# A change to a kernel

A Trainium2 kernel in raw Bass. Each change is traced through the code before it is run; then its result is given, and at the end why.

## The inputs

From the reference program:

~~~python
kernel_name = 'mk_flamingo_gated_d1_seqx_r2_6e1307'
~~~

The reference program's inputs, by name, type and shape:

~~~text
x: float32 [4, 1024, 2048]
ctx_4096: float32 [4, 64, 2048]
g_xattn: float32 [1]
g_ffn: float32 [1]
L0_xattn_Wq: float32 [2048, 2048]
L0_xattn_bq: float32 [2048]
L0_xattn_Wk: float32 [2048, 2048]
L0_xattn_bk: float32 [2048]
L0_ffn_Wq: float32 [64, 2048]
L0_ffn_Wr: float32 [48, 64]
L0_ffn_aux_keys: float32 [512, 64]
L0_ffn_aux_values: float32 [512, 2048]
L0_ffn_Wvd: float32 [128, 2048]
L0_ffn_Wvu: float32 [2048, 128]
L0_ffn_Wu1: float32 [512, 2048]
L0_ffn_bu1: float32 [512]
L0_ffn_Wu2: float32 [1, 512]
L0_ffn_bu2: float32 [1]
L0_ffn_gate_w1: float32 []
L0_ffn_gate_bias: float32 []
L0_ffn_log_rel: float32 [512]
~~~

## The kernel

This version passes the check below. Parts that the changes do not touch are left out, as marked.

~~~python
from contextlib import ExitStack
import concourse.bass as bass
from concourse import mybir
P = 128
D = 2048
KC = D // P
BATCH, SEQ, NCTX = 4, 1024, 64
TILES = BATCH * SEQ // P
PAIRS = TILES // 2
CR = BATCH * NCTX
HU = 512
BOT, RDIM, NSLOT, VB, TOPK = 64, 48, 512, 128, 8
QN = 512
QUADS, LANES = 4, 32
WQ_RING = 3
GROUPS = KC // 4
# ... lines 17 to 34 left out
def f32(ap):
    return ap.bitcast(F32)
def past(engine, sem, n):
    if not (isinstance(n, int) and n <= 0):
        engine.wait_ge(sem, n)
# ... lines 40 to 44 left out
def at(t, i):
    return t[:, bass.ds(i, 1), :].rearrange("p o n -> p (o n)")
class Memory:
    def __init__(self, nc, ctx, tag):
        self.nc, self.ctx, self.tag = nc, ctx, tag
    def sb(self, name, shape, dt=F32):
        return self.ctx.enter_context(self.nc.sbuf_tensor(f"{self.tag}_{name}", shape, dt))
    def ps(self, name, shape=(P, QN), dt=F32):
        return self.ctx.enter_context(self.nc.psum_tensor(f"{self.tag}_{name}", list(shape), dt))
    def sem(self, name):
        return self.ctx.enter_context(self.nc.semaphore(f"{self.tag}_{name}"))
def transpose_group(pe, bank, src, g, ident, rows=P, spread=False):
    for k in range(4):
        c = 4 * g + k
# ... lines 59 to 64 stand in the diff
        rows, T, ctxT, KT = keep["rows"], keep["T"], keep["ctxT"], keep["KT"]
        ident, ones, bias = keep["ident"], keep["ones"], keep["bias_cols"]
        crow = [keep["cent"][:, r * KC // 2:(r + 1) * KC // 2, :].rearrange("p c n -> p (c n)").bitcast(F32)
                for r in range(2)]
        raw = m.sb("bias_rows", [2 * KC, P])
        stats = [m.sb(f"stats{r}", [P, 4, 6]) for r in range(2)]
        mv = [m.sb(f"mv{r}", [P, 2]) for r in range(2)]
        diag = [m.sb(f"diag{r}", [P, P]) for r in range(2)]
        kf = [m.sb(f"key_f32_{u}", [P, CR]) for u in range(2)]
# ... lines 74 to 82 stand in the diff
        rows_in = [m.sem(f"rows_in{u}") for u in range(2)]
        wq_summed, wq_mean = m.sem("wq_summed"), m.sem("wq_mean")
        turned, hi_done, lo_done = m.sem("turned"), m.sem("hi_done"), m.sem("lo_done")
# ... lines 86 to 108 stand in the diff
                    sp.wait_ge(turned, C + GROUPS * (2 * j + u - 1))
                    load(sp, 2 * j + u, u)
            load_wq(sp, io, keep, 0)
            for u in range(2):
                sp.wait_ge(turned, C + GROUPS * (KC + u - 1))
                load_wq(sp, io, keep, u + 1)
        @block.gpsimd
        def _(pool):
            pool.memset(ident[:], 0.0).then_inc(ident_zero, 1)
            pool.memset(ones[:], 1.0).then_inc(ident_done, 1)
            pool.wait_ge(ident_zero, 1)
            pool.affine_select(out=ident[:], in_=ident[:], compare_op=ALU.not_equal, fill=1.0, base=0,
# ... lines 121 to 143 stand in the diff
                    if not first:
                        pe.wait_ge(biased, n - 1)
                    for g in range(GROUPS):
                        pe.wait_ge(lo_done, C + GROUPS * n + g + 1)
                        for c in range(4 * g, 4 * g + 4):
                            ins = split_product(pe, kp[u][:, 0:CR], (T[u][0][:, c, :], T[u][1][:, c, :]),
# ... lines 150 to 167 stand in the diff
        def ctx_part(n, part):
            r, g = n // GROUPS, n % GROUPS
# ... lines 170 to 176 stand in the diff
                                   bank[g][:].rearrange("p (k n) -> p k n", k=4),
                                   ACT.Copy).then_inc(hi_done, 1)
            def key_parts(n, u):
# ... lines 180 to 189 stand in the diff
                        act.wait_ge(wq_mean, 1)
                        wq_high(act, keep, 0).then_inc(next_hi, 1)
            for n in range(C):
# ... lines 193 to 207 stand in the diff
                    dve.tensor_tensor(T[u][1][:, 4 * g:4 * g + 4, :],
                                      bank[g][:].rearrange("p (k n) -> p k n", k=4),
                                      f32(T[u][0][:, 4 * g:4 * g + 4, :]), ALU.subtract).then_inc(lo_done, 1)
            def key_parts(n, u):
                dve.wait_ge(product, n + 1)
                dve.tensor_scalar(kf[u][:], kp[u][:, 0:CR], bias[:, bass.ds(n, 1)], None,
                                  ALU.add).then_inc(biased, 1)
                dve.drain()
                dve.scalar_tensor_tensor(dot[:], kf[u][:], bias[:, bass.ds(KC + n, 1)], dot[:],
                                         ALU.mult, ALU.add).then_inc(dot_done, 1)
                dve.wait_ge(key_hi, n + 1)
                hi = f32(KT[0][:, bass.ds(n, 1), :]).rearrange("p o n -> p (o n)")
                dve.tensor_tensor(KT[1][:, bass.ds(n, 1), :].rearrange("p o n -> p (o n)"), kf[u][:], hi,
                                  ALU.subtract)
            def body(j, last=False):
# ... lines 223 to 228 stand in the diff
                        wq_negative_mean(dve, keep, 0).then_inc(wq_mean, 1)
# ... lines 230 to 242 stand in the diff
                dve.drain()
# ... lines 244 to 257 stand in the diff
                              ATT_SCALE, None, ALU.mult)
def wq_slot(n):
    return (2, 0, 1)[n % WQ_RING]
def load_wq(sp, io, keep, n):
    sp.dma_start(keep["rows"][wq_slot(n)][:], io["Wq"][n * P:(n + 1) * P, :]).then_inc(keep["wq_in"][n % WQ_RING], 16)
def wq_sum(act, keep, n):
    rows = keep["rows"][wq_slot(n)]
    act.wait_ge(keep["wq_in"][n % WQ_RING], 16 * (n // WQ_RING + 1))
    return act.activation(rows[:], rows[:], ACT.Copy, accum_out=keep["wq_sum"][:, n:n + 1])
def wq_negative_mean(dve, keep, n):
    return dve.tensor_scalar(keep["wq_nmean"][:, n:n + 1], keep["wq_sum"][:, n:n + 1], -1.0 / D, None, ALU.mult)
def wq_high(act, keep, n):
    return act.activation(keep["T"][n % 2][0][:].rearrange("p c x -> p (c x)"), keep["rows"][wq_slot(n)][:],
                          ACT.Identity, bias=keep["wq_nmean"][:, n:n + 1])
def wq_low(dve, keep, n):
    hi, lo = (t[:].rearrange("p c x -> p (c x)") for t in keep["T"][n % 2])
    return dve.scalar_tensor_tensor(lo, keep["rows"][wq_slot(n)][:], keep["wq_nmean"][:, n:n + 1], f32(hi),
                                    ALU.add, ALU.subtract)
def score_weights_block(nc, io, scr, keep):
    with ExitStack() as ctx:
        m = Memory(nc, ctx, "sw")
# ... lines 279 to 285 stand in the diff
        out_hi, out_lo = m.sem("out_hi"), m.sem("out_lo")
        block = ctx.enter_context(nc.Block())
        HALVES = [slice(h * KC // 2, (h + 1) * KC // 2) for h in range(2)]
        @block.sync
        def _(sp):
            load_ffn(sp, io, rows, keep["ffn_in"], 0)
            for n in range(WQ_RING, KC):
                if n > WQ_RING:
                    sp.wait_ge(lo_done, n - WQ_RING)
                load_wq(sp, io, keep, n)
            for n in range(1, FFN_RING):
                sp.wait_ge(lo_done, KC - FFN_RING + n)
                load_ffn(sp, io, rows, keep["ffn_in"], n)
            for k in range(KC // 4):
                sp.wait_ge(out_lo, 2 * k + 2)
                for part in range(2):
                    sp.dma_start(scr["mt"][part].rearrange("(c p) n -> p c n", p=P)[:, 4 * k:4 * k + 4, :],
                                 f32(out[part][:, 4 * k:4 * k + 4, :])).then_inc(keep["mt_out"], 16)
# ... lines 304 to 312 stand in the diff
                    pool.dma_start(scr["cent"][part].rearrange("(p c) n -> p c n", c=KC)[:, HALVES[h], :],
                                   f32(ctxT[part][:, HALVES[h], :])).then_inc(keep["cent_out"], 16)
        @block.scalar
        def _(act):
            def row_sum(n):
                wq_sum(act, keep, n).then_inc(row_summed, 1)
            def weights_hi(n):
                act.wait_ge(row_mean, n)
                if n > 1:
                    act.wait_ge(used, n - 1)
                wq_high(act, keep, n).then_inc(hi_done, 1)
            row_sum(1)
            for n in range(1, KC):
# ... lines 326 to 328 left out
                if n == 6:
                    act.wait_ge(summed, 1)
                if n in (6, 7):
                    act.activation(ctxT[0][:, HALVES[n - 6], :], cent[:, HALVES[n - 6], :],
                                   ACT.Copy).then_inc(cent_hi, 1)
            for b in range(KC // 2):
                act.wait_ge(product, b + 1)
                act.activation(out[0][:, 2 * b:2 * b + 2, :], bank[b][:].rearrange("p (c n) -> p c n", c=2),
                               ACT.Copy).then_inc(out_hi, 1)
        @block.vector
        def _(dve):
# ... lines 340 to 342 left out
            def weights_lo(n):
                dve.wait_ge(hi_done, n)
                wq_low(dve, keep, n).then_inc(lo_done, 1)
            row_mean_of(1)
            for n in range(1, KC):
# ... lines 348 to 350 left out
                if n in (6, 7):
                    dve.wait_ge(cent_hi, n - 5)
                    dve.tensor_tensor(ctxT[1][:, HALVES[n - 6], :], cent[:, HALVES[n - 6], :],
                                      f32(ctxT[0][:, HALVES[n - 6], :]), ALU.subtract).then_inc(cent_lo, 1)
            for b in range(KC // 2):
                dve.wait_ge(out_hi, b + 1)
                dve.tensor_tensor(out[1][:, 2 * b:2 * b + 2, :], bank[b][:].rearrange("p (c n) -> p c n", c=2),
                                  f32(out[0][:, 2 * b:2 * b + 2, :]), ALU.subtract).then_inc(out_lo, 1)
        @block.tensor
        def _(pe):
            def step(n, u, first=False, last=False):
                hi, lo = T[u]
                if not first:
                    pe.wait_ge(lo_done, n)
                for c in range(KC):
# ... lines 366 to 368 left out
                    if last and c % 2 == 1:
                        ins.then_inc(product, 1)
# ... lines 371 to 388 left out
def load_ffn(sp, io, rows, sems, n):
    (src, r), u = ffn_jobs(io)[n], ffn_buffer(n)
# ... lines 391 to 393 left out
    else:
        sp.dma_start(rows[u][0:r, :], src).then_inc(sems[u], 16)
def ffn_block(nc, io, scr, keep):
    with ExitStack() as ctx:
        m = Memory(nc, ctx, "fw")
        ident, W = keep["ident"], keep["weights"]
        rows = keep["rows"]
# ... lines 401 to 411 left out
        bank = [m.ps(f"bank{i}") for i in range(GROUPS)]
        ps_av, ps_small, ps_rk, ps_g = m.ps("av"), m.ps("small"), m.ps("rk"), m.ps("g")
        rows_in = keep["ffn_in"]
        small_in, late_in, wvu_stored = m.sem("small_in"), m.sem("late_in"), m.sem("wvu_stored")
        turned, hi_done, lo_done = m.sem("turned"), m.sem("hi_done"), m.sem("lo_done")
        product, av_out, av_turned, av_kept = m.sem("product"), m.sem("av_out"), m.sem("av_turned"), m.sem("av_kept")
        keys_turned, keys_out, wr_turned, wr_out = (m.sem("keys_turned"), m.sem("keys_out"),
                                                    m.sem("wr_turned"), m.sem("wr_out"))
        wr2_done, ak2_done = m.sem("wr2_done"), m.sem("ak2_done")
        rk_ready, rk_out, g_ready = m.sem("rk_ready"), m.sem("rk_out"), m.sem("g_ready")
        slot_f32, slot_hi = m.sem("slot_f32"), m.sem("slot_hi")
        rs1, rs2, q2s = keep["rs1"], keep["rs2"], keep["q2s"]
        row_sum, row_nmean = m.sb("row_sum", [P, 1]), m.sb("row_nmean", [P, 1])
        centred = m.sem("centred")
        block = ctx.enter_context(nc.Block())
# ... lines 427 to 432 left out
        jobs = [(r, dst) for (_, r), dst in zip(ffn_jobs(io), targets)]
        @block.sync
        def _(sp):
            sp.dma_start(wr[:], io["Wr"]).then_inc(small_in, 16)
            sp.dma_start(ak[:], io["aux_keys"].rearrange("(t p) b -> p t b", p=P)).then_inc(small_in, 16)
            for half in range(2):
                sp.dma_start(logr[BOT:BOT + 2, half * NSLOT:(half + 1) * NSLOT],
                             io["log_rel"].rearrange("(a n) -> a n", a=1).broadcast_to([2, NSLOT])
                             ).then_inc(small_in, 16)
            for n in range(FFN_RING, len(jobs)):
                sp.wait_ge(turned, GROUPS * (n - FFN_RING + 1))
                load_ffn(sp, io, rows, rows_in, n)
            for n in ("bu1", "wu2"):
                sp.dma_start(keep[n][:], io[n].rearrange("(a n) -> a n", a=1).broadcast_to([P, HU])
# ... lines 447 to 456 stand in the diff
            def turn_values(k):
                pe.wait_ge(av_out, k + 1)
                if k:
                    pe.wait_ge(av_kept, k)
                for t in range(2):
                    ins = pe.transpose(ps_rk[:, t * P:(t + 1) * P], avT[:, t * P:(t + 1) * P], ident[:])
                ins.then_inc(av_turned, 1)
            for n, (r, _) in enumerate(jobs):
                if n in CENTRED_JOBS:
                    pe.wait_ge(centred, CENTRED_JOBS.index(n) + 1)
                else:
                    pe.wait_ge(rows_in[ffn_buffer(n)], 16 * (n // FFN_RING + 1))
                for g in range(GROUPS):
                    if n:
                        pe.wait_ge(lo_done, GROUPS * (n - 1) + g + 1)
                    transpose_group(pe, bank[g], rows[ffn_buffer(n)], g, ident, r,
                                    n in CENTRED_JOBS).then_inc(turned, 1)
                if n in PRODUCTS:
                    pe.wait_ge(lo_done, GROUPS * n)
# ... lines 476 to 478 left out
                    ins.then_inc(product, 1)
                if n - 1 in PRODUCTS:
                    turn_values(PRODUCTS.index(n - 1))
                if n == 2:
                    pe.wait_ge(small_in, 16 * 4)
                    for t in range(4):
                        ins = pe.transpose(ps_small[0:BOT, t * P:(t + 1) * P], ak[:, t, :], ident[:])
                    ins.then_inc(keys_turned, 1)
                    pe.transpose(ps_g[0:BOT, 0:RDIM], wr[:], ident[0:RDIM, 0:RDIM]).then_inc(wr_turned, 1)
# ... lines 488 to 502 left out
        def _(act):
            def centre(n):
                own, r = rows[ffn_buffer(n)], jobs[n][0]
                act.wait_ge(rows_in[ffn_buffer(n)], 16 * (n // FFN_RING + 1))
                act.activation(own[0:r, :], own[0:r, :], ACT.Copy, accum_out=row_sum[0:r, :])
                act.drain()
                act.activation(row_nmean[0:r, :], row_sum[0:r, :], ACT.Copy, scale=-1.0 / D)
                act.drain()
                act.activation(own[0:r, :], own[0:r, :], ACT.Identity,
                               bias=row_nmean[0:r, 0:1]).then_inc(centred, 1)
            for n, (r, dst) in enumerate(jobs):
# ... lines 514 to 519 left out
                if n == 6:
                    act.wait_ge(product, 1)
                if n == 8:
                    act.wait_ge(product, 2)
                for g in range(GROUPS):
                    act.wait_ge(turned, GROUPS * n + g + 1)
                    act.activation(dst[0][:, 4 * g:4 * g + 4, :],
                                   bank[g][:, 0:4 * r].rearrange("p (k n) -> p k n", k=4),
                                   ACT.Copy).then_inc(hi_done, 1)
                if n == 2:
                    act.wait_ge(small_in, 16 * 4)
                    act.activation(wr2[:, 0:BOT], wr[:], ACT.Copy)
                    act.activation(wr2[:, BOT:2 * BOT], wr[:], ACT.Copy).then_inc(wr2_done, 1)
                    act.activation(ak2[:, :, 0:BOT], ak[:], ACT.Copy, scale=0.125)
                    act.activation(ak2[:, :, BOT:2 * BOT], ak[:], ACT.Copy, scale=0.125).then_inc(ak2_done, 1)
                if n == 7:
# ... lines 536 to 538 left out
                    act.activation(rs2[BOT:BOT + 2, :], logr[BOT:BOT + 2, :], ACT.Copy).then_inc(slot_hi, 1)
        @block.vector
        def _(dve):
            dve.memset(q2s[BOT:BOT + 2, :].bitcast(F32), 1.0)
            for n, (r, dst) in enumerate(jobs):
                if n == CENTRED_JOBS[0]:
                    dve.wait_ge(keep["mt_out"], MT_STORED)
                for g in range(GROUPS):
                    turned_group = bank[g][:, 0:4 * r].rearrange("p (k n) -> p k n", k=4)
                    if n == WVU:
                        dve.wait_ge(turned, GROUPS * n + g + 1)
                        dve.tensor_copy(wvuT[:, 4 * g:4 * g + 4, :], turned_group).then_inc(lo_done, 1)
                    else:
                        dve.wait_ge(hi_done, high_parts(n) + g + 1)
                        dve.tensor_tensor(dst[1][:, 4 * g:4 * g + 4, :], turned_group,
                                          f32(dst[0][:, 4 * g:4 * g + 4, :]), ALU.subtract).then_inc(lo_done, 1)
                if n in PRODUCTS:
                    dve.wait_ge(product, PRODUCTS.index(n) + 1)
# ... lines 557 to 575 left out
                if n == 7:
                    dve.wait_ge(slot_hi, 1)
                    dve.tensor_tensor(rs2[0:BOT, 0:NSLOT], gate2[0:BOT, :], f32(rs1[0:BOT, 0:NSLOT]), ALU.subtract)
                    dve.tensor_tensor(rs2[0:BOT, NSLOT:2 * NSLOT], akT8[0:BOT, :],
                                      f32(rs1[0:BOT, NSLOT:2 * NSLOT]), ALU.subtract)
                    dve.tensor_tensor(rs2[BOT:BOT + 1, :], logr[BOT:BOT + 1, :], f32(rs2[BOT:BOT + 1, :]),
                                      ALU.subtract)
            dve.wait_ge(late_in, 32)
            dve.tensor_scalar(keep["wu2"][:], keep["wu2"][:], 0.5, None, ALU.mult)
# ... lines 585 to 595 stand in the diff
def join_batch_b(sp, scr, done, part, k):
    sp.dma_start(scr["b"][part, :, :, :, k, :],
                 scr[("mt", "cent")[k]][part].rearrange("(p c) (b n) -> p c b n", c=KC, n=NCTX)).then_inc(done, 16)
def load_joined_b(sp, scr, keep, b):
    for part in range(2):
        sp.dma_start(f32(keep["bw"][part][:, :, 0:2 * NCTX]),
                     scr["b"][part, :, :, bass.ds(b, 1), :, :].rearrange("p c o k n -> p c (o k n)")
                     ).then_inc(keep["b_in"], 16)
def load_ctx(sp, scr, keep, b):
    for half in range(2):
        sp.dma_start(f32(keep["ctx_out"][1][half * NCTX:(half + 1) * NCTX, b % 2, :]),
                     scr["ctx"][b * NCTX:(b + 1) * NCTX, :]).then_inc(keep["ctx_in"][b % 2], 16)
def context_high(act, keep, done, b):
    hi, raw = keep["ctx_out"]
    act.wait_ge(keep["ctx_in"][b % 2], 32 * (b // 2 + 1))
    act.activation(hi[:, b % 2, :], f32(raw[:, b % 2, :]), ACT.Copy).then_inc(done, 1)
def context_low(engine, keep, high_done, done, b):
    hi, raw = keep["ctx_out"]
    engine.wait_ge(high_done, b + 1)
    engine.tensor_tensor(raw[:, b % 2, :], f32(raw[:, b % 2, :]), f32(hi[:, b % 2, :]),
                         ALU.subtract).then_inc(done, 1)
def load_batch_b(sp, scr, keep, b):
    for part in range(2):
        for k, name in enumerate(("mt", "cent")):
            sp.dma_start(f32(keep["bw"][part][:, :, k * NCTX:(k + 1) * NCTX]),
                         scr[name][part].rearrange("(p c) n -> p c n", c=KC)[:, :, bass.ds(b * NCTX, NCTX)]
                         ).then_inc(keep["b_in"], 16)
def token_block(nc, io, scr, keep):
    with ExitStack() as ctx:
        m = Memory(nc, ctx, "tk")
        ident = keep["ident"]
        bw, wu, rs1, rs2, av = keep["bw"], keep["wu"], keep["rs1"], keep["rs2"], keep["av"]
        blocks, plain = keep["blocks"], keep["plain"]
# ... lines 629 to 651 left out
        bank = [m.ps(f"bank{i}") for i in range(2)]
        psA, psB = m.ps("hidden_sum"), [m.ps(f"b_sum{u}") for u in range(2)]
        psR, psS, psM = m.ps("router"), m.ps("slots"), m.ps("small")
        cT, tgx = keep["ctxT"], keep["tgx"]
# ... lines 656 to 660 left out
        S = {n: m.sem(n) for n in (
            "cw_product", "cw_padded", "cw_scaled", "cw_high", "cw_low", "cw_stored", "cw_in", "joined", "turned", "x_hi",
            "x_lo", "b_sum", "c_sum",
            "row_sum", "mean", "squares", "rstd1", "neg_scores", "exp", "att", "att_turned", "att_hi", "att_lo",
# ... lines 665 to 669 left out
        mean, var, rstd, learned = (keep["stats"][:, :, k] for k in range(4))
        v = {n: hw[:, k * TILES:(k + 1) * TILES] for k, n in enumerate(names)}
        total, rowsum, half_bu2 = (hw[:, len(names) * TILES + k:len(names) * TILES + k + 1] for k in range(3))
        ps_total = psA
        b_in = keep["b_in"]
        block = ctx.enter_context(nc.Block())
        G = GROUPS
        def load_batch_cw(sp, b):
            for half in range(2):
                sp.dma_start(f32(cw1[half * NCTX:(half + 1) * NCTX, :]),
                             scr["cw"][0, bass.ds(b * NCTX, NCTX), :]).then_inc(S["cw_in"], 16)
# ... lines 681 to 687 stand in the diff
        def _(sp):
            sp.wait_ge(keep["mt_out"], MT_STORED)
            sp.wait_ge(keep["cent_out"], 16 * 4)
            load_batch_b(sp, scr, keep, 0)
            for r in range(2):
                sp.wait_ge(S["cw_low"], r + 1)
                for part, src in ((0, f32(cw_hi[r])), (1, cw_lo[r])):
                    sp.dma_start(scr["cw"][part, r * P:(r + 1) * P, :], src).then_inc(S["cw_stored"], 16)
# ... lines 696 to 698 left out
            for t in range(1, 8):
                load_tile(sp, t)
                if 1 < t < 6:
                    join_batch_b(sp, scr, S["joined"], *divmod(t - 2, 2))
            sp.wait_ge(S["cw_stored"], 64)
            sp.wait_ge(S["joined"], 64)
            with sp.Fori(1, BATCH) as b:
# ... lines 706 to 713 left out
            sp.wait_ge(S["turned"], G * TILES)
# ... lines 715 to 725 left out
        def _(pe):
# ... lines 727 to 738 left out
            def late_query(t):
                pe.wait_ge(S["query"], t + 1)
                past(pe, S["z_out"], t - 1)
                pe.transpose(q_turned_ps, q2, ident[:]).then_inc(S["q_turned"], 1)
# ... lines 743 to 756 left out
            def late_z(t, last=False):
                pe.wait_ge(S["w_out"], t + 1)
                pe.wait_ge(S["q_hi"], t + 1 if last else t + 2)
                pe.wait_ge(S["q_lo"], t + 1 if last else t + 2)
# ... lines 761 to 763 left out
            def tile(t, u, late=True, late_z_too=True, first=False, second=False, j=None):
# ... lines 765 to 785 left out
                pe.transpose(att_turned_ps, att2[u], ident[:]).then_inc(S["att_turned"], 1)
# ... lines 787 to 826 left out
        def _(act):
            def x_hi(t, u, g):
                act.wait_ge(S["turned"], G * t + g + 1)
                act.activation(xT[u][0][:, 4 * g:4 * g + 4, :], bank[g % 2][:].rearrange("p (k n) -> p k n", k=4),
                               ACT.Copy).then_inc(S["x_hi"], 1)
# ... lines 832 to 838 left out
            def late_q_hi(t):
# ... lines 840 to 842 left out
                act.activation(q2s[0:BOT, :], q_turned_ps[0:BOT, :], ACT.Copy).then_inc(S["q_hi"], 1)
            def att_hi(t):
                act.wait_ge(S["att_turned"], t + 1)
                act.activation(attS[:], att_turned_ps, ACT.Copy).then_inc(S["att_hi"], 1)
# ... lines 847 to 849 left out
            def late_w_out(t):
                act.wait_ge(S["w_turned"], t + 1)
                past(act, S["z_sum"], t)
                act.activation(wT, psR[:], ACT.Copy).then_inc(S["w_out"], 1)
# ... lines 854 to 856 left out
            def row_sum(t, u):
                act.wait_ge(keep["plain_in"], 16 * t + 16)
                act.activation(plain[:], plain[:], ACT.Copy, accum_out=rsum[u][:]).then_inc(S["row_sum"], 1)
            def squares(t, u):
                act.wait_ge(S["mean"], t + 1)
# ... lines 862 to 885 left out
            def context_hi(r):
                act.wait_ge(S["cw_scaled"], r + 1)
                act.activation(cw_hi[r], cw[r], ACT.Copy).then_inc(S["cw_high"], 1)
# ... lines 889 to 917 left out
            act.activation(keep["wvu_out"][0], f32(keep["wvu_out"][1]), ACT.Copy).then_inc(keep["wvu_hi"], 1)
# ... lines 919 to 921 left out
        def _(pool):
            def power(out, in_, tmp):
                pool.tensor_tensor(tmp, in_, keep["eps"][:], ALU.add)
                pool.drain()
                return pool.tensor_tensor(out, tmp, keep["minus_half"][:], ALU.pow)
            def first_mean(t, u):
                pool.wait_ge(S["row_sum"], t + 1)
                pool.tensor_tensor(mv[u][:, 0:1], rsum[u][:], keep["inv_d"][:], ALU.mult).then_inc(S["mean"], 1)
            def first_rstd(t, u):
                pool.wait_ge(S["squares"], t + 1)
                pool.tensor_tensor(mv[u][:, 1:2], rsq[u][:], keep["inv_d"][:], ALU.mult)
                pool.drain()
                power(rstd1[u][:], mv[u][:, 1:2], ve1[:]).then_inc(S["rstd1"], 1)
            def late(t, u):
                pool.drain()
# ... lines 937 to 953 left out
            pool.drain()
            pool.memset(keep["inv_d"][:], 1.0 / D)
            pool.drain()
            pool.memset(f32(cw2[NCTX:P, :]), 0.0).then_inc(S["cw_padded"], 1)
            pool.drain()
            pool.memset(keep["eps"][:], EPS).then_inc(S["kept_stats"], 1)
            pool.drain()
# ... lines 961 to 984 left out
        def _(dve):
            def turn_x(t, g):
                dve.transpose(bank[g % 2][:].rearrange("p (c k j) -> p c k j", c=4, j=LANES),
                              blocks[:].rearrange("p (k i c) -> p c k i", k=P // LANES, c=KC)[:, 4 * g:4 * g + 4]
                              ).then_inc(S["turned"], 1)
            def turn_ready(t):
                dve.wait_ge(keep["blocks_in"], 16 * QUADS * (t + 1))
            def x_lo(t, u, g):
                dve.wait_ge(S["x_hi"], G * t + g + 1)
                dve.tensor_tensor(xT[u][1][:, 4 * g:4 * g + 4, :], bank[g % 2][:].rearrange("p (k n) -> p k n", k=4),
                                  f32(xT[u][0][:, 4 * g:4 * g + 4, :]), ALU.subtract).then_inc(S["x_lo"], 1)
            def soft_scores(t, u, batch):
# ... lines 997 to 999 left out
                dve.drain()
# ... lines 1001 to 1003 left out
                dve.drain()
                dve.tensor_reduce(neg_max[:], neg_s, AX.X, ALU.min).then_inc(S["neg_scores"], 1)
            def soft_att(t, u, first):
                dve.wait_ge(S["exp"], t + 1)
                dve.reciprocal(einv[:], esum[:])
                dve.drain()
# ... lines 1010 to 1018 left out
            def late_stats(t, u, batch, first):
# ... lines 1020 to 1022 left out
                dve.tensor_tensor_reduce(junk, psB[u][:, NCTX:2 * NCTX], att2[u][:, 0:NCTX],
                                         keep["cov_scale"][:, 0:1], mvk[u][:, 1:2],
                                         ALU.mult, ALU.add, st2[u][:, 1:2]).then_inc(S["var1"], 1)
                dve.scalar_tensor_tensor(junk2, att2[u][:, 0:NCTX], 1.0, at(keep["mu_scaled"], batch),
                                         ALU.mult, ALU.mult, accum_out=shift[:])
                dve.drain()
                dve.tensor_tensor(st2[u][:, 0:1], shift[:], mvk[u][:, 0:1], ALU.add)
            def late_scale(t, u):
# ... lines 1031 to 1036 left out
                dve.scalar_tensor_tensor(hid[:, UA:HU], psA[:, 0:UB], st2[u][:, 2:3], keep["bu1"][:, UA:HU], ALU.mult,
                                         ALU.add).then_inc(S["hidden"], 1)
            def late_q_lo(t):
                dve.wait_ge(S["q_hi"], t + 1)
                dve.tensor_tensor(qS[BOT:P, :], q_turned_ps[BOT:P, :], f32(qS[BOT:P, :]),
                                  ALU.subtract).then_inc(S["q_lo"], 1)
            def late_poly(t):
                dve.wait_ge(S["square"], t + 1)
                dve.tensor_scalar(act1, act1, 0.044715, 1.0, ALU.mult, ALU.add).then_inc(S["poly"], 1)
            def late_slots(t):
# ... lines 1047 to 1049 left out
                dve.drain()
                dve.match_replace(picked, top8[:], psR[:], PICKED)
                dve.drain()
                dve.tensor_scalar(picked, picked, PICKED, OUT_OF_RANGE, ALU.is_lt, ALU.mult)
                dve.drain()
                dve.tensor_tensor_reduce(ws, psS[:], picked, 1.0, -3.0e38, ALU.add, ALU.max, wmax[:])
                dve.drain()
# ... lines 1057 to 1062 left out
            def late_z(t):
                dve.wait_ge(S["slot_exp"], t + 1)
                dve.reciprocal(winv[:], wsum[:])
                dve.drain()
# ... lines 1067 to 1069 left out
            def gates():
                def op(f, *args, **kw):
                    ins = f(*args, **kw)
                    dve.drain()
# ... lines 1074 to 1079 left out
                dve.tensor_scalar(v["one_plus"], v["ratio"], 1.0, None, ALU.add).then_inc(S["ready"], 1)
                context_low(dve, keep, keep["ctx_hi"], keep["ctx_lo"], 0)
                dve.drain()
# ... lines 1083 to 1090 left out
                dve.tensor_reduce(rowsum, v["log"], AX.X, ALU.add).then_inc(S["log_summed"], 1)
# ... lines 1092 to 1101 left out
                dve.tensor_scalar(v["u"], v["u"], keep["w1"][:, 0:1], keep["gb"][:, 0:1], ALU.mult,
                                  ALU.add).then_inc(S["squashed"], 1)
                dve.wait_ge(keep["wvu_hi"], 1)
                dve.tensor_tensor(keep["wvu_out"][1], f32(keep["wvu_out"][1]), f32(keep["wvu_out"][0]),
                                  ALU.subtract).then_inc(keep["wvu_lo"], 1)
# ... lines 1107 to 1116 left out
            def tile(t, u, j, late=True, late_z_too=True, last=False, first=False, second=False):
# ... lines 1118 to 1140 left out
                if first:
                    x_lo(t + 1, 1 - u, 0)
                    x_lo(t + 1, 1 - u, 1)
                    dve.drain()
# ... lines 1145 to 1165 left out
            def context_lo(r):
                dve.wait_ge(S["cw_high"], r + 1)
                dve.tensor_tensor(cw_lo[r], cw[r], f32(cw_hi[r]), ALU.subtract).then_inc(S["cw_low"], 1)
# ... lines 1169 to 1175 left out
            for g in range(G):
                x_lo(0, 0, g)
                if g < 2:
                    dve.drain()
# ... lines 1180 to 1201 left out
def output_block(nc, io, scr, keep):
    with ExitStack() as ctx:
        m = Memory(nc, ctx, "ob")
        ident = keep["ident"]
# ... lines 1206 to 1214 left out
        stored = [m.sem(f"stored{s}") for s in range(RING)]
        S = {n: m.sem(n) for n in ("scaled", "turned", "hi", "lo", "affine", "summed", "added")}
# ... lines 1217 to 1220 left out
        def _(sp):
            for s in (RING - 2, RING - 1):
                load_x(sp, io, x, x_in, s, s)
            for t in range(RING, TILES):
                b, k = divmod(t, PER_BATCH)
                if k == PER_BATCH - 1 and b + 1 < BATCH:
                    sp.wait_ge(S["summed"], 4 * PER_BATCH * b)
# ... lines 1228 to 1231 left out
        def _(pe):
            def turn(t, u):
                pe.wait_ge(S["scaled"], t + 1)
                pe.transpose(turn_ps[u][:, 0:P], az[u][:, 0:P], ident[:])
                pe.transpose(turn_ps[u][:, P:2 * P], az[u][:, P:2 * P], ident[:]).then_inc(S["turned"], 1)
            def chunk(t, u, n, b):
# ... lines 1238 to 1242 left out
                split_product(pe, po[n][:], (azT[u][:, P:2 * P], zl[u]), (wvu[0][:, cols], wvu[1][:, cols]),
                              False, True).then_inc(S["summed"], 1)
# ... lines 1245 to 1255 left out
        def _(act):
            def hi(t, u):
                act.wait_ge(S["turned"], t + 1)
                act.activation(azT[u], turn_ps[u][:, 0:2 * P], ACT.Copy).then_inc(S["hi"], 1)
# ... lines 1260 to 1279 left out
        def _(dve):
# ... lines 1281 to 1286 left out
            def lo(t, u):
# ... lines 1288 to 1290 left out
                dve.tensor_tensor(zl[u], turn_ps[u][:, P:2 * P], f32(azT[u][:, P:2 * P]),
                                  ALU.subtract).then_inc(S["lo"], 1)
            def add(t, s, n):
                dve.wait_ge(S["summed"], 4 * t + n + 1)
# ... lines 1295 to 1297 left out
                dve.tensor_tensor(x[s][:, cols], x[s][:, cols], po[n][:], ALU.add).then_inc(S["added"], 1)
            scale(0, 0)
            lo(0, 0)
            for t in range(TILES):
# ... lines 1302 to 1309 left out
                add(t, s, 3)
                b, k = divmod(t, PER_BATCH)
                if k == 5 and b + 1 < BATCH:
                    context_low(dve, keep, keep["ctx_hi"], keep["ctx_lo"], b + 1)
def gated_cross_attention_and_memory(nc, io):
    scr = {
        "mt": nc.dram_tensor("scratch_mt", [2, D, CR], F32).ap(),
        "cent": nc.dram_tensor("scratch_centred", [2, D, CR], F32).ap(),
        "b": nc.dram_tensor("scratch_b", [2, P, KC, BATCH, 2, NCTX], F32).ap(),
        "cw": nc.dram_tensor("scratch_cw", [2, CR, CWN], F32).ap(),
        "ctx": nc.dram_tensor("scratch_ctx", [CR, D], F32).ap(),
        "wvu": nc.dram_tensor("scratch_wvu", [P, D], F32).ap(),
    }
    with ExitStack() as outer:
        m = Memory(nc, outer, "k")
        keep = {
            "ident": m.sb("ident", [P, P]), "ones": m.sb("ones", [P, P]),
# ... lines 1327 to 1330 left out
            "rows": [m.sb(f"rows{u}", [P, D]) for u in range(FFN_RING)],
            "Z": [m.sb(f"turned{i}", [P, KC * CR], F32R) for i in range(2)],
        }
        way_out = m.sb("way_out", [P, 2 * CWN], F32R)
        keep["out_rows"] = keep["rows"][2:] + keep["rows"][:2]
        keep["blocks"], keep["plain"] = keep["rows"][2:]
        keep["cw_hi"] = [way_out[:, r * CWN:(r + 1) * CWN] for r in range(2)]
        keep["ctxT"] = [z[:].rearrange("p (c n) -> p c n", n=CR) for z in keep["Z"]]
        for n in ("tgx", "tgf", "w1", "gb", "bu2", "minus_half", "inv_d", "eps", "cov_scale"):
            keep[n] = m.sb(n, [P, 1])
        for n in ("f_x", "f_0", "f_att", "f_z"):
            keep[n] = m.sb(n, [P, TILES])
        for n in ("ctx_hi", "ctx_lo", "ctx_stored", "cent_out", "b_in", "wvu_in", "wvu_hi", "wvu_lo",
                  "mt_out", "blocks_in", "plain_in"):
            keep[n] = m.sem(n)
        for n, count in (("wq_in", WQ_RING), ("ffn_in", FFN_RING), ("ctx_in", 2),
                         ("out_x_in", OUT_RING)):
            keep[n] = [m.sem(f"{n}{i}") for i in range(count)]
# ... lines 1349 to 1354 stand in the diff
            keep["mt_low"] = m.sb("mt_low", [P, KC, CR], F32R)
            keep["KT"].append(m.sb("KT1", [P, KC, CR], F32R))
            keep["T"][0].append(m.sb("T01", [P, KC, P], F32R))
            keep["T"][1] += [m.sb(f"T1{i}", [P, KC, P], F32R) for i in range(2)]
            keep["wq_sum"], keep["wq_nmean"] = m.sb("wq_sum", [P, KC]), m.sb("wq_nmean", [P, KC])
            keys_block(nc, io, scr, keep)
            score_weights_block(nc, io, scr, keep)
        with ExitStack() as second:
            own = keep["out_rows"] if "out_rows" in keep else keep["rows"]
# ... lines 1364 to 1371 left out
            W = keep["weights"] = [m.sb(f"weights{i}", [P, KC * (BW + UB)], F32R) for i in range(2)]
# ... lines 1373 to 1386 left out
_INS = {"x": "x", "ctx_4096": "ctx", "g_xattn": "g_xattn", "g_ffn": "g_ffn", "L0_xattn_Wq": "Wq",
        "L0_xattn_bq": "bq", "L0_xattn_Wk": "Wk", "L0_xattn_bk": "bk", "L0_ffn_Wq": "fWq", "L0_ffn_Wr": "Wr",
# ... lines 1389 to 1392 left out
_SHAPES = {"x": (BATCH * SEQ, D), "ctx": (CR, D), "g_xattn": (1, 1), "g_ffn": (1, 1), "bu2": (1, 1),
# ... lines 1394 to 1400 left out
    arrays, io = {}, {}
# ... lines 1402 to 1406 left out
        io[short] = nc.dram_tensor(f"in_{short}_dram", a.shape, _mybir.dt.from_np(a.dtype), kind="ExternalInput").ap()
# ... lines 1408 to 1411 left out
~~~

## The check

Each version is built for the chip and then run in the instruction-level simulator with its race detector on. The run must end, and the outputs must be finite and agree with the reference within bounds. A version can fail by a data race, a semaphore race, a deadlock, NaN or inf, wrong values, a read of memory that it has not written, or a refusal by the build. The simulator fills memory that was never written with NaN and refuses most reads of bytes that still belong to an earlier tile.

## Change 1, to the kernel above

~~~diff
--- before.py
+++ after.py
@@ -59,6 +59,14 @@
         part = slice(c, D, KC) if spread else slice(c * P, (c + 1) * P)
         ins = pe.transpose(bank[:, k * rows:(k + 1) * rows], src[0:rows, part], ident[0:rows, 0:rows])
     return ins
+def load_in_blocks(sp, src, n, dst, done):
+    view = src.rearrange("(t k j) (q f) -> t q j k f", k=P // LANES, j=LANES, q=QUADS)
+    for q in range(QUADS):
+        sp.dma_start(dst[q * LANES:(q + 1) * LANES, :].rearrange("j (k f) -> j k f", f=QN),
+                     view[bass.ds(n, 1), q].rearrange("o j k f -> (o j) k f")).then_inc(done, 16)
+def turn_blocks(dve, bank, src, g):
+    return dve.transpose(bank[:].rearrange("p (c k j) -> p c k j", c=4, j=LANES),
+                         src[:].rearrange("p (k c i) -> p c k i", k=P // LANES, i=LANES)[:, 4 * g:4 * g + 4])
 def keys_block(nc, io, scr, keep):
     with ExitStack() as ctx:
         m = Memory(nc, ctx, "ky")
@@ -74,9 +82,11 @@
         dot = m.sb("bq_dot", [P, CR])
         bank = [m.ps(f"bank{i}") for i in range(GROUPS)]
         kp = [m.ps(f"keys{u}") for u in range(2)]
+        plain_ps = m.ps("plain")
         ps_small = m.ps("small")
         ps_row, ps_mu, ps_bias = ps_small[:, 0:CR], ps_small[:, CR:2 * CR], ps_small[:, 0:2 * KC]
-        quarters_in, rest_in = m.sem("quarters_in"), m.sem("rest_in")
+        blocks_in = [m.sem(f"blocks_in{r}") for r in range(2)]
+        crow_in, plain_turned, plain_out = m.sem("crow_in"), m.sem("plain_turned"), m.sem("plain_out")
         small_in, ident_zero, ident_done = m.sem("small_in"), m.sem("ident_zero"), m.sem("ident_done")
         diag_done, mu_ready, bias_turned = m.sem("diag_done"), m.sem("mu_ready"), m.sem("bias_turned")
         gates_ready, next_hi = m.sem("gates_ready"), m.sem("next_hi")
@@ -86,23 +96,23 @@
         product, biased, key_hi = m.sem("product"), m.sem("biased"), m.sem("key_hi")
         dot_done, row_done = m.sem("dot_done"), m.sem("row_done")
         block = ctx.enter_context(nc.Block())
-        wk = io["Wk"].rearrange("(t p) d -> t p d", p=P)
         C = 2 * GROUPS
         def load(sp, n, u):
-            sp.dma_start(rows[u][:], wk[bass.ds(n, 1)].rearrange("o p d -> p (o d)")).then_inc(rows_in[u], 16)
+            load_in_blocks(sp, io["Wk"], n, rows[u], rows_in[u])
         @block.sync
         def _(sp):
-            for g in range(GROUPS):
-                sp.dma_start(crow[0][:, g * QN:(g + 1) * QN],
-                             io["ctx"][0:P, g * QN:(g + 1) * QN]).then_inc(quarters_in, 16)
-            sp.dma_start(crow[1], io["ctx"][P:2 * P, :]).then_inc(rest_in, 16)
-            load(sp, 0, 0)
+            for r in range(2):
+                load_in_blocks(sp, io["ctx"], r, rows[2 + r], blocks_in[r])
+                if r == 0:
+                    load(sp, 0, 0)
+            load(sp, 1, 1)
             sp.dma_start(raw[0:KC, :], io["bk"].rearrange("(c p) -> c p", p=P)).then_inc(small_in, 16)
             sp.dma_start(raw[KC:2 * KC, :], io["bq"].rearrange("(c p) -> c p", p=P)).then_inc(small_in, 16)
             for dst, src in (("tgx", "g_xattn"), ("tgf", "g_ffn"), ("w1", "gate_w1"), ("gb", "gate_bias"),
                              ("bu2", "bu2")):
                 sp.dma_start(keep[dst][:], io[src].broadcast_to([P, 1])).then_inc(small_in, 16)
-            load(sp, 1, 1)
+            for r in range(2):
+                sp.dma_start(crow[r], io["ctx"][r * P:(r + 1) * P, :]).then_inc(crow_in, 16)
             sp.dma_start(scr["ctx"], io["ctx"]).then_inc(keep["ctx_stored"], 16)
             with sp.Fori(1, KC // 2) as j:
                 for u in range(2):
@@ -121,23 +131,10 @@
                                pattern=[[-1, P]], channel_multiplier=1).then_inc(ident_done, 1)
         @block.tensor
         def _(pe):
-            pe.wait_ge(ident_done, 2)
-            for n in range(C):
-                if n == 0:
-                    pe.wait_ge(quarters_in, 16 * GROUPS)
-                if n == GROUPS:
-                    pe.wait_ge(rest_in, 16)
-                if n >= GROUPS:
-                    pe.wait_ge(lo_done, n - GROUPS + 1)
-                transpose_group(pe, bank[n % GROUPS], crow[n // GROUPS], n % GROUPS, ident,
-                                spread=True).then_inc(turned, 1)
-            for g in range(GROUPS):
-                if g == 0:
-                    pe.wait_ge(rows_in[0], 16)
-                pe.wait_ge(lo_done, C + g - GROUPS + 1)
-                transpose_group(pe, bank[g], rows[0], g, ident, spread=True).then_inc(turned, 1)
-            pe.wait_ge(small_in, 16 * 7)
-            pe.transpose(ps_bias[:, 0:2 * KC], raw[:], ident[0:2 * KC, 0:2 * KC]).then_inc(bias_turned, 1)
+            def plain_turn(n):
+                if n:
+                    pe.wait_ge(plain_out, n)
+                transpose_group(pe, plain_ps, crow[n // GROUPS], n % GROUPS, ident, spread=True).then_inc(plain_turned, 1)
             def body(j, first=False, last=False):
                 for u in range(2):
                     n = 2 * j + u
@@ -150,18 +147,19 @@
                                                 (ctxT[0][:, c, :], ctxT[1][:, c, :]), c == 0, c == KC - 1)
                         if g == GROUPS - 1:
                             ins.then_inc(product, 1)
-                        if last and u == 1:
-                            continue
-                        if g == 0:
-                            pe.wait_ge(rows_in[1 - u], 16 * (j + 1 + u))
-                        transpose_group(pe, bank[g], rows[1 - u], g, ident, spread=True).then_inc(turned, 1)
+                        if last:
+                            plain_turn(GROUPS * u + g)
+            pe.wait_ge(ident_done, 2)
+            pe.wait_ge(small_in, 16 * 7)
+            pe.transpose(ps_bias[:, 0:2 * KC], raw[:], ident[0:2 * KC, 0:2 * KC]).then_inc(bias_turned, 1)
             body(0, first=True)
+            with pe.Fori(1, KC // 2 - 1) as j:
+                body(j)
             pe.wait_ge(diag_done, 2)
             for r in range(2):
                 ins = pe.matmul(ps_mu[:, r * P:(r + 1) * P], ones[:], diag[r][:], start=True, stop=True)
             ins.then_inc(mu_ready, 1)
-            with pe.Fori(1, KC // 2 - 1) as j:
-                body(j)
+            pe.wait_ge(crow_in, 32)
             body(KC // 2 - 1, last=True)
             pe.wait_ge(dot_done, KC)
             pe.matmul(ps_row[:, 0:CR], ones[:], dot[:], start=True, stop=True).then_inc(row_done, 1)
@@ -170,7 +168,14 @@
             return ctxT[part][:, 4 * g:4 * g + 4, r * P:(r + 1) * P]
         @block.scalar
         def _(act):
-            def parts_hi(n, u):
+            def plain_copy(n):
+                act.wait_ge(plain_turned, n + 1)
+                r, g = divmod(n, GROUPS)
+                act.activation(keep["ctx_plain"][:, 4 * g:4 * g + 4, r * P:(r + 1) * P],
+                               plain_ps[:].rearrange("p (k n) -> p k n", k=4), ACT.Copy).then_inc(plain_out, 1)
+            def parts_hi(n, u, first=False):
+                if not first:
+                    act.wait_ge(product, n - 1)
                 for g in range(GROUPS):
                     act.wait_ge(turned, C + GROUPS * n + g + 1)
                     act.activation(T[u][0][:, 4 * g:4 * g + 4, :],
@@ -180,10 +185,13 @@
                 act.wait_ge(biased, n + 1)
                 act.activation(KT[0][:, bass.ds(n, 1), :].rearrange("p o n -> p (o n)"), kf[u][:],
                                ACT.Copy).then_inc(key_hi, 1)
-            def body(j, last=False):
+            def body(j, first=False, last=False):
                 for u in range(2):
                     if not (last and u == 1):
-                        parts_hi(2 * j + u + 1, 1 - u)
+                        parts_hi(2 * j + u + 1, 1 - u, first and u == 0)
+                    if last:
+                        for g in range(GROUPS):
+                            plain_copy(GROUPS * u + g)
                     key_parts(2 * j + u, u)
                     if last and u == 0:
                         wq_sum(act, keep, 0).then_inc(wq_summed, 1)
@@ -193,15 +201,23 @@
                 act.wait_ge(turned, n + 1)
                 act.activation(ctx_part(n, 0), bank[n % GROUPS][:].rearrange("p (k n) -> p k n", k=4),
                                ACT.Copy).then_inc(hi_done, 1)
-            parts_hi(0, 0)
+            parts_hi(0, 0, first=True)
             act.wait_ge(small_in, 16 * 7)
             act.activation(keep["tgx"][:], keep["tgx"][:], ACT.Tanh).then_inc(gates_ready, 1)
             act.activation(keep["tgf"][:], keep["tgf"][:], ACT.Tanh).then_inc(gates_ready, 1)
-            with act.Fori(0, KC // 2 - 1) as j:
+            body(0, first=True)
+            with act.Fori(1, KC // 2 - 1) as j:
                 body(j)
             body(KC // 2 - 1, last=True)
         @block.vector
         def _(dve):
+            def turn(src, n):
+                for g in range(GROUPS):
+                    turn_blocks(dve, bank[g], src, g).then_inc(turned, 1)
+            def turn_weights(j, u):
+                dve.drain()
+                dve.wait_ge(rows_in[u], 16 * QUADS * (j + 1))
+                turn(rows[u], 2 * j + u)
             def parts_lo(n, u):
                 for g in range(GROUPS):
                     dve.wait_ge(hi_done, C + GROUPS * n + g + 1)
@@ -223,6 +239,8 @@
                 for u in range(2):
                     if not (last and u == 1):
                         parts_lo(2 * j + u + 1, 1 - u)
+                    if not last:
+                        turn_weights(j + 1, u)
                     key_parts(2 * j + u, u)
                     if last and u == 0:
                         dve.wait_ge(wq_summed, 1)
@@ -230,13 +248,23 @@
                         dve.wait_ge(next_hi, 1)
                         wq_low(dve, keep, 0)
             dve.memset(dot[:], 0.0)
-            for n in range(C):
-                dve.wait_ge(hi_done, n + 1)
-                dve.tensor_tensor(ctx_part(n, 1), bank[n % GROUPS][:].rearrange("p (k n) -> p k n", k=4),
-                                  f32(ctx_part(n, 0)), ALU.subtract).then_inc(lo_done, 1)
+            for r in range(2):
+                dve.wait_ge(blocks_in[r], 16 * QUADS)
+                if r:
+                    dve.drain()
+                turn(rows[2 + r], r)
+                for n in range(GROUPS * r, GROUPS * r + GROUPS):
+                    dve.wait_ge(hi_done, n + 1)
+                    dve.tensor_tensor(ctx_part(n, 1), bank[n % GROUPS][:].rearrange("p (k n) -> p k n", k=4),
+                                      f32(ctx_part(n, 0)), ALU.subtract).then_inc(lo_done, 1)
+            turn_weights(0, 0)
             parts_lo(0, 0)
+            turn_weights(0, 1)
             dve.wait_ge(bias_turned, 1)
             dve.tensor_copy(bias[:], ps_bias[:, 0:2 * KC])
+            dve.drain()
+            body(0)
+            dve.wait_ge(crow_in, 32)
             for r in range(2):
                 for k in range(4):
                     dve.bn_stats(stats[r][:, k, :], crow[r][:, k * QN:(k + 1) * QN])
@@ -244,14 +272,13 @@
                 dve.bn_aggr(mv[r][:], stats[r][:])
                 dve.drain()
                 dve.tensor_scalar(diag[r][:], ident[:], mv[r][:, 0:1], None, ALU.mult).then_inc(diag_done, 1)
-            body(0)
+            with dve.Fori(1, KC // 2 - 1) as j:
+                body(j)
             dve.wait_ge(mu_ready, 1)
             dve.tensor_copy(keep["mu_all"][:], ps_mu[:, 0:CR])
             dve.wait_ge(gates_ready, 2)
             dve.tensor_scalar(keep["mu_scaled"][:].rearrange("p b n -> p (b n)"), ps_mu[:, 0:CR],
                               keep["tgx"][:, 0:1], None, ALU.mult)
-            with dve.Fori(1, KC // 2 - 1) as j:
-                body(j)
             body(KC // 2 - 1, last=True)
             dve.wait_ge(row_done, 1)
             dve.tensor_scalar(keep["bq_rows"][:].rearrange("p b n -> p (b n)"), ps_row[:, 0:CR],
@@ -279,7 +306,7 @@
         rows, T, KT, ctxT = keep["rows"], keep["T"], keep["KT"], keep["ctxT"]
         cent = f32(keep["cent"][:])
         out = [keep["cent"][:], keep["mt_low"][:]]
-        shifted, summed, cent_hi, cent_lo = m.sem("shifted"), m.sem("summed"), m.sem("cent_hi"), m.sem("cent_lo")
+        summed, cent_hi, cent_lo = m.sem("summed"), m.sem("cent_hi"), m.sem("cent_lo")
         bank = [m.ps(f"mt{i}") for i in range(KC // 2)]
         row_summed, row_mean = m.sem("row_summed"), m.sem("row_mean")
         hi_done, lo_done, used, product = m.sem("hi_done"), m.sem("lo_done"), m.sem("used"), m.sem("product")
@@ -304,9 +331,7 @@
         @block.gpsimd
         def _(pool):
             mean = keep["mu_all"][:].unsqueeze(1).broadcast_to([P, KC, CR])
-            pool.tensor_tensor(cent, f32(ctxT[0][:]), mean, ALU.subtract).then_inc(shifted, 1)
-            pool.wait_ge(shifted, 1)
-            pool.tensor_tensor(cent, cent, f32(ctxT[1][:]), ALU.add).then_inc(summed, 1)
+            pool.tensor_tensor(cent, keep["ctx_plain"], mean, ALU.subtract).then_inc(summed, 1)
             for h in range(2):
                 pool.wait_ge(cent_lo, h + 1)
                 for part in range(2):
@@ -447,10 +472,13 @@
                              ).then_inc(late_in, 16)
             sp.wait_ge(lo_done, GROUPS * (WVU + 1))
             sp.dma_start(scr["wvu"], wvuT.rearrange("p c n -> p (c n)")).then_inc(wvu_stored, 16)
-            for u, load in ((2, load_blocks), (3, load_rows)):
+            for u in (2, 3):
                 last = max(n for n in range(len(jobs)) if ffn_buffer(n) == u)
                 sp.wait_ge(turned, GROUPS * (last + 1))
-                load(sp, io, keep, 0)
+                if u == 2:
+                    load_in_blocks(sp, io["x"], 0, keep["blocks"], keep["blocks_in"])
+                else:
+                    load_rows(sp, io, keep, 0)
             sp.wait_ge(wvu_stored, 16)
         @block.tensor
         def _(pe):
@@ -585,11 +613,6 @@
 def load_x(sp, io, rows, sems, t, u):
     sp.dma_start(rows[u][:], io["x"].rearrange("(t p) d -> t p d", p=P)[bass.ds(t, 1)].rearrange("o p d -> p (o d)")
                  ).then_inc(sems[u], 16)
-def load_blocks(sp, io, keep, t):
-    view = io["x"].rearrange("(t k j) (q f) -> t q j k f", k=P // LANES, j=LANES, q=QUADS)
-    for q in range(QUADS):
-        sp.dma_start(keep["blocks"][q * LANES:(q + 1) * LANES, :].rearrange("j (k f) -> j k f", f=QN),
-                     view[bass.ds(t, 1), q].rearrange("o j k f -> (o j) k f")).then_inc(keep["blocks_in"], 16)
 def load_rows(sp, io, keep, t):
     sp.dma_start(keep["plain"][:], io["x"].rearrange("(t p) d -> t p d", p=P)[bass.ds(t, 1)]
                  .rearrange("o p d -> p (o d)")).then_inc(keep["plain_in"], 16)
@@ -681,7 +704,7 @@
             sp.dma_start(f32(cw2[0:NCTX, :]), scr["cw"][1, bass.ds(b * NCTX, NCTX), :]).then_inc(S["cw_in"], 16)
         def load_tile(sp, t):
             sp.wait_ge(S["turned"], G * t)
-            load_blocks(sp, io, keep, t)
+            load_in_blocks(sp, io["x"], t, keep["blocks"], keep["blocks_in"])
             sp.wait_ge(S["squares"], t)
             load_rows(sp, io, keep, t)
         @block.sync
@@ -1349,6 +1372,7 @@
         with ExitStack() as first:
             m = Memory(nc, first, "a")
             keep["cent"] = m.sb("cent", [P, KC, CR], F32R)
+            keep["ctx_plain"] = keep["z"][:].rearrange("p (c k) v -> p c (k v)", k=2)
             keep["KT"] = [m.sb("KT0", [P, KC, CR], F32R)]
             keep["T"] = [[m.sb("T00", [P, KC, P], F32R)], []]
             m.sb("filler", [P, KC * (BW + UB) - 2 * KC * CR - KC * P])
~~~

### Trace

1. The hunks in order.
 - Helpers `load_in_blocks` and `turn_blocks` are added.
 - `keys_block` gains bank `plain_ps` and sems `blocks_in[0..1]`, `crow_in`, `plain_turned`, `plain_out`; `quarters_in` and `rest_in` go.
 - sync: ctx goes blockwise to `rows[2]`, `rows[3]`, Wk blockwise to `rows[0]`, `rows[1]`; `crow` is loaded late.
 - tensor: the ctx and Wk transposes go, `plain_turn` is added, and the mean matmul moves after the loop.
 - scalar: `plain_copy` is added, `parts_hi` waits on `product`, and body 0 is peeled.
 - vector: it now turns ctx and weights; the statistics move after `body(0)`, the loop before `mu_ready`.
 - score weights: `cent` becomes `ctx_plain` minus mean, and `shifted` goes.
 - ffn and token: `load_blocks` is replaced. Setup: `ctx_plain` is a view of `keep["z"]`.

2. Layout. Partition 32q+j of the destination holds, at k*512+f, source row 32k+j, column 512q+f. `"p (k c i) -> p c k i"` gives c=16, and the 32x32 turn puts feature 512q+32c+i on partition 32q+i, column 32k+j. The old `spread=True` order was 16p+c, which is 512q+16i+c. Does the changed order spoil a product? Wk and ctx both go through `turn_blocks`, so the key contraction pairs equal features. The later user of context, `cent`, now reads `ctx_plain`, made with `spread=True`. `ctxT` is then overwritten from `cent` in score weights. The token turn keeps `"p (k i c)"`. The orders agree.

3. Legality of the turn. VectorE reads fp32 SBUF and writes 4-byte PSUM in 32x32 blocks, as `turn_x` does; shapes are 4x4x32 on both sides and one 2 KiB bank. PSUM use is `bank` 4, `kp` 2, `plain_ps` 1, `ps_small` 1: exactly 8 banks, which the Trainium skill's PSUM page gives.

4. Load counts. Each tile adds 4*16=64 to `rows_in[u]`; `turn_weights(j, u)` waits 64(j+1): 64 for tiles 0 and 1, 128 for 2 and 3, 512 for 14 and 15. Could a second load mix into the count? `load(sp, 2j+u, u)` first waits `turned` at 8+4(2j+u-1). For tile 2 that is 12, tile 0 fully turned, after its wait for 64. For tile 15 it is 64, tile 13 turned. No overlap. `load_wq(0)` into `rows[2]` follows these waits, past the ctx turn at 8; slots 0 and 1 wait 68 and 72, tiles 14 and 15 turned.

5. Who turns what. Vector turns tile 0, then 1, then `turn_weights(j + 1, u)` turns 2j+2+u: 2 and 3 in `body(0)`, 14 and 15 in j=6, none in the last body. `turned` ends at 8+64=72, and all its increments are now vector's.

6. Bank reuse. Before tile n+1 is written to `bank[g]`, tile n's scalar read is closed by `dve.wait_ge(hi_done, ...)` in `parts_lo`. Vector's own read is closed by `dve.drain()` at the top of `turn_weights`. For ctx r=1 the `if r: dve.drain()` line does the same. Does scalar read a bank being written? It waits `turned` per group, while vector has moved to the next bank, a different one.

7. `T` reuse. The removed tensor transposes had ordered scalar's overwrite of `T[u]`. Now `act.wait_ge(product, n - 1)`: tile 2 waits 1, tile 15 waits 14, so tile n-2 is finished. Tiles 0 and 1 are the only skips, and both buffers are fresh then. `parts_lo` inherits the order through `hi_done`. The next-block preload into `T[0]` follows `biased` 15, hence product 15 (tile 14).

8. Removed waits. Vector formerly knew `ident` through `turned`. It now reads it for `diag` after `dve.wait_ge(bias_turned, 1)`, and tensor issues that transpose after `ident_done` 2. `bias` is followed by a new drain before `body(0)`. `crow` is read by vector and tensor after `crow_in` 32, both DMAs complete. `small_in` totals 2+5=7 DMAs.

9. Deadlock, early. Vector waits `bias_turned`; tensor needs only ident and small inputs. `body(0)`, u=0: `parts_lo(1)` needs scalar's tile 1 high part, turned already; tile 2 needs sync, whose gate is `turned` 12, met. Sync's statements before its loop have no waits. `key_parts(0)`: product, biased, `key_hi` follow in a chain. At u=1 scalar waits product 1, already reached.

10. Deadlock, late. Vector leaves its loop after `key_parts(13)`, product 14. Tensor reaches the same point, waits `diag_done` 2 (made after `body(0)`), and raises `mu_ready`; vector then enters the last body. Tensor j=7, u=0 needs `lo_done` for tile 14, made in vector's j=6. `plain_turn(1)` waits `plain_out` 1; scalar gets there after `parts_hi(15)`, which needs product 14 and `turned` 72, both in place. Product 15 is attached before `plain_turn(3)`, so key parts of tile 14 go on. At u=1 scalar copies 4..7 while tensor waits `lo_done` for tile 15, made by vector at u=0. The `wq_mean` wait's enclosing condition is partly unprinted; vector raises it after `wq_summed`, so either half works. No cycle.

11. `plain_ps`: the next four transposes wait `plain_out` n, and scalar waits the increment on the fourth; in-order TensorE completion, which the skill's TensorE page states, covers the first three. The accumulating `kp` group is in another bank, so the transpose clears nothing of it.

12. `ps_small`: the mean matmul waits `diag_done`, after the vector read of `ps_bias` and drains. `ps_row` waits `dot_done` 16, after vector's reads of `ps_mu`, with drains in `key_parts` between.

13. `ctx_plain`: is every byte written? Eight copies cover 4 chunks by 128 columns, all of 16x256, before the block ends. `z` is declared in unprinted lines; a [P, 32, 128] shape fits `(c k) v` with k=2. Its dtype is also unprinted. Pool reads it in the next block. `cent` holds `crow` only until its readers finish in `keys_block`; pool overwrites it in the next. No SBUF tensor is added.

14. Callers. ffn and token pass `io["x"]`, `keep["blocks"]`, `keep["blocks_in"]`, the same four DMAs as before. No printed use of `shifted`, `wk` or `load_blocks` remains.

15. Weighing: the riskiest new access is vector's rewrite of `bank[g]` just after its own and scalar's reads, closed by `hi_done` and the drain in `turn_weights`; next is `T[u][0]`, closed by the product wait. The feature order is restored by `ctx_plain`. The residual doubt is the unprinted declaration of `z`. The forecast is a pass.

Verdict before the run: it passes the check (chance of passing: 84 in 100).

### Result

The version passed the check. It also gave the right result on a Trainium2 chip.

## Why change 1 passed

A near version failed with a semaphore race:

~~~text
SemaphoreRace: DVE (I-707) waits for semaphore $128 ky_blocks_in >= 64, which can be met by SP (I-52) (incremented it to 16), SP (I-53) (incremented it to 32), SP (I-54) (incremented it to 48), SP (I-55) (incremented it to 64) and also by SP (I-60) (incremented it to 80), SP (I-61) (incremented it to 96), SP (I-62) (incremented it to 112), SP (I-63) (incremented it to 128): on hardware the wait may pass after either.
~~~

From that version to this one:

~~~diff
--- before.py
+++ after.py
@@ -86,6 +86,6 @@
         ps_small = m.ps("small")
         ps_row, ps_mu, ps_bias = ps_small[:, 0:CR], ps_small[:, CR:2 * CR], ps_small[:, 0:2 * KC]
-        blocks_in, crow_in, plain_turned, plain_out = (m.sem(n) for n in ("blocks_in", "crow_in", "plain_turned",
-                                                                          "plain_out"))
+        blocks_in = [m.sem(f"blocks_in{r}") for r in range(2)]
+        crow_in, plain_turned, plain_out = m.sem("crow_in"), m.sem("plain_turned"), m.sem("plain_out")
         small_in, ident_zero, ident_done = m.sem("small_in"), m.sem("ident_zero"), m.sem("ident_done")
         diag_done, mu_ready, bias_turned = m.sem("diag_done"), m.sem("mu_ready"), m.sem("bias_turned")
@@ -103,5 +103,5 @@
         def _(sp):
             for r in range(2):
-                load_in_blocks(sp, io["ctx"], r, rows[2 + r], blocks_in)
+                load_in_blocks(sp, io["ctx"], r, rows[2 + r], blocks_in[r])
                 if r == 0:
                     load(sp, 0, 0)
@@ -250,5 +250,5 @@
             dve.memset(dot[:], 0.0)
             for r in range(2):
-                dve.wait_ge(blocks_in, 16 * QUADS * (r + 1))
+                dve.wait_ge(blocks_in[r], 16 * QUADS)
                 if r:
                     dve.drain()
~~~

The place easiest to break is the context load at the start. `load_in_blocks` issues four DMAs per tile, each adding 16, and sync issues both context tiles with only `load(sp, 0, 0)` between them and no wait.

The near version put both tiles on one `blocks_in`. Its total was 128, and vector's first wait was for 64. The message names I-52 to I-55 (16 to 64) and I-60 to I-63 (80 to 128) as both able to meet that wait; likely these are the loads into `rows[2]` and `rows[3]`. The skill's DMA page gives the rule: each DMA's engines finish independently, and completion is not FIFO per issuing engine. Early increments of the second tile can therefore fill the count while part of the first is still missing.

Here `blocks_in = [m.sem(f"blocks_in{r}") for r in range(2)]` gives each tile its own semaphore. Each receives exactly 64, and `dve.wait_ge(blocks_in[r], 16 * QUADS)` asks for all 64, so no other increment can stand in.

`rows_in[u]` does carry several tiles, but the wait on `turned` (12 before tile 2) holds each further load until vector has passed the earlier wait. `crow_in` and `small_in` are waited at their totals, 32 and 112.

The trace in hindsight. The forecast was right. One remark is false, without effect on the verdict: step 10 calls the condition around the `wq_mean` wait partly unprinted, but the line numbers run on from the diff, so it is the printed `if last and u == 0:`. Step 4 comes closest to the deciding rule: it asks whether a second load can mix into the count and answers for `rows_in` with the `turned` gate, 12 for tile 2 and 64 for tile 15. It never puts that question to `blocks_in`, where two ungated loads follow one another, so the line that separates the passing version from its neighbour is named in step 1 only. Step 15 ranks bank reuse as riskiest instead. Step 13 rested on the unprinted declaration of `z`; the pass and the correct chip result settle it for this version.

To carry over. When a load is split into several DMAs and two such loads are issued without a wait between them, check that each has its own semaphore, or that the only wait is for their full total.
